# A change to a kernel

A Trainium2 kernel in raw Bass. Each change is traced through the code before it is run; then its result is given, and at the end why.

## The inputs

From the reference program:

~~~python
kernel_name = 'mk_seq_postln_d1_jaxref_r4_5ff36b'
~~~

The reference program's inputs, by name, type and shape:

~~~text
L0_attn_x: float32 [8, 512, 256]
L0_attn_W_disp: float32 [256, 256]
L0_attn_W_val: float32 [256, 256]
L0_attn_rel_pos_emb: float32 [64, 16]
L0_attn_strain_fused_w: float32 [32, 16]
L0_attn_strain_fused_b: float32 [32]
L0_attn_pos_proj_w: float32 [16, 16]
L0_attn_bond_out_w: float32 [1, 16]
L0_attn_damage_out_w: float32 [1, 16]
L0_attn_damage_out_b: float32 [1]
L0_attn_c_proj_w: float32 [256, 256]
L0_ffn_W1: float32 [1024, 256]
L0_ffn_b1: float32 [1024]
L0_ffn_W2: float32 [256, 1024]
L0_ffn_b2: float32 [256]
~~~

## The kernel

This version passes the check below. Parts that the changes do not touch are left out, as marked.

~~~python
import concourse.bass as bass
from concourse import mybir
from concourse.alu_op_type import AluOpType as ALU
from contextlib import ExitStack
ACT = mybir.ActivationFunctionType
AX_X = mybir.AxisListType.X
F32 = mybir.dt.float32
P = 128
B, T, C = 8, 512, 256
NH, HS, BD = 16, 16, 16
W = 64
FF = 4 * C
# ... lines 13 to 15 left out
CC = C // P
TB = T // P
KB = T // W
MS = W // 4
SLOTS = 8
BAND = 2 * W
# ... lines 22 to 27 stand in the diff
def on_vector(w):
    return sum(1 for v in range(w) if v not in POOL_SLOTS)
def on_pool(w):
    return w - on_vector(w)
ND, NP_ = on_vector(W), on_pool(W)
def gelu_groups():
    groups, w = [], 0
    while w < W:
        pair = w not in POOL_SLOTS and w % 4 < 3 and w + 1 not in POOL_SLOTS
# ... lines 37 to 41 left out
def gelus_through(w):
    return sum(1 for first, _ in GELUS if first <= w)
def first_token(w):
    return W - 4 - 4 * (w // 4)
def post_ln_block(nc, xT, x_rows, w_disp, w_valT, relT, strain_wT, strain_b, pos_wT, bond_w, damage_w,
                  damage_b, c_projT, w1T, b1, w2T, b2, out):
    scratch = nc.dram_tensor("band_scratch", (KB, W, NH * BAND), F32, kind="Internal").ap()
    with ExitStack() as ctx:
        def sb(name, *shape):
            return ctx.enter_context(nc.sbuf_tensor(name, list(shape), F32))
        def sem(name):
            return ctx.enter_context(nc.semaphore(name))
        ring = sb("ring", P, SLOTS, HG, T)
        G = sb("G", P, HG, W + T)
        xg = sb("xg", P, CC, T)
        xv = sb("xv", P, CC, W + T)
        lg_sb = sb("lg_sb", P, 2, T)
        L = sb("L", P, TB * HG, 2, W, HPG)
        E_ = sb("E_", P, TB, NH, W)
# ... lines 61 to 63 left out
        o_sb = sb("o_sb", P, 2, C)
        oT_sb = sb("oT_sb", P, 2, CC, P)
        xt = sb("xt", P, TB, C)
        x1T = sb("x1T", P, CC, HALF)
        hT = sb("hT", P, FC, HALF)
        mx = sb("mx", P, TB * NH)
        rden = sb("rden", P, 2, NH)
        stats = sb("stats", P, 2 * TB, 6)
        mv = sb("mv", P, 2 * TB, 2)
        ve = sb("ve", P, 2 * TB)
        rstd = sb("rstd", P, 2 * TB)
        minus_half = sb("minus_half", P, 1)
        Wc = sb("Wc", P, CC, HG, P)
        wv = sb("wv", P, CC, C)
        cp = sb("cp", P, CC, C)
        w1 = sb("w1", P, CC, FF)
        w2 = sb("w2", P, FC, C)
# ... lines 81 to 83 left out
        mask = sb("mask", P, W)
        posb = sb("posb", P, W)
# ... lines 86 to 88 left out
        b2_sb = sb("b2_sb", P, C)
# ... lines 90 to 93 left out
        rel = ring[0:16, 1, 2, 0:W]
        wtmp = hT[:].rearrange("p a b -> p (a b)")
        def ps(name):
            return ctx.enter_context(nc.psum_tensor(name, [P, 512], F32))
        lg_ps = [ps("lg_ps0"), ps("lg_ps1")]
        lt_ps = ps("lt_ps")
# ... lines 100 to 106 stand in the diff
        tern_step, tern_done = sem("tern_step"), sem("tern_done")
        scratch_zero = sem("scratch_zero")
        xg_in, xv_in, xt_in = sem("xg_in"), sem("xv_in"), sem("xt_in")
        g_full, g_evac = sem("g_full"), sem("g_evac")
        diff_dve, diff_pool = sem("diff_dve"), sem("diff_pool")
        gelu_done, slot_used = sem("gelu_done"), sem("slot_used")
        lg_evac = sem("lg_evac")
# ... lines 114 to 120 stand in the diff
        v_full, v_evac = sem("v_full"), sem("v_evac")
        ot_full, ot_evac = sem("ot_full"), sem("ot_evac")
        cp_full, sum_done, stat_done = sem("cp_full"), sem("sum_done"), sem("stat_done")
        aggr_done, ve_done, rstd_done = sem("aggr_done"), sem("ve_done"), sem("rstd_done")
        norm_done = sem("norm_done")
        xt_full, xt_evac, b2_added = sem("xt_full"), sem("xt_evac"), sem("b2_added")
        h_full, h_gelu = sem("h_full"), sem("h_gelu")
        f2_full = sem("f2_full")
        stored = sem("stored")
        def wait(eng, s, n):
# ... lines 131 to 142 stand in the diff
            def load(dst, src, s):
                sp.dma_start(dst, src).then_inc(s, 16)
            load(wd, w_disp.rearrange("(g p) c -> p g c", p=64), loads_a)
            load(xg[:], xT[0].rearrange("(c p) t -> p c t", p=P), xg_in)
            load(rel, relT, loads_a)
            sp.wait_ge(zeros_done, 1)
            for h in range(HPG):
                load(bdiag[16 * h:16 * h + 16, 32 * h:32 * h + 32], strain_wT, loads_a)
                load(ppw[:, h, 0:16], pos_wT, loads_a)
                load(sbias[32 * h:32 * h + 32, :], strain_b.rearrange("(f a) -> f a", a=1), loads_a)
                for kind, src in ((0, bond_w), (1, damage_w)):
                    row = 32 * h + 16 * kind
                    dst = bass.AP(tensor=wlog[:].tensor, offset=row * 128 + 16 * kind + h, ap=[[128, 16], [36, 4], [1, 1]])
                    with nc.allow_non_contiguous_dma(reason="64 weights, once"):
                        load(dst, bass.AP(tensor=src.tensor, offset=0, ap=[[1, 16], [0, 4], [1, 1]]), loads_a)
            load(dbias[:, 0:1], damage_b.partition_broadcast(P), loads_b)
            load(b2_sb[:], b2.partition_broadcast(P), loads_b)
            load(b1_sb[:], b1, loads_b)
            load(wv[:], w_valT.rearrange("(c p) n -> p c n", p=P), loads_b)
            load(cp[:], c_projT.rearrange("(c p) n -> p c n", p=P), loads_b)
            load(w1[:], w1T.rearrange("(c p) n -> p c n", p=P), loads_c)
            load(w2[:], w2T.rearrange("(c p) n -> p c n", p=P), loads_c)
            sp.wait_ge(zeros_done, 2)
            ez = E_[:, :, :, :].rearrange("p a b c -> p (a b c)")
# ... lines 167 to 200 stand in the diff
        def _(act):
            act.wait_ge(loads_b, 80)
            nc.scalar.mul(dbias[:, 1:2], dbias[:, 0:1], 0.5).then_inc(prep_done, 1)
            act.wait_ge(loads_c, 32)
            nc.scalar.activation(wtmp, w1[:].rearrange("p a b -> p (a b)"), ACT.Abs,
                                 accum_out=tern[:, 0:1]).then_inc(tern_sum, 1)
# ... lines 207 to 215 stand in the diff
                        wait(act, diff_pool, NP_ * j + on_pool(w + n))
                        nc.scalar.activation(v, v, ACT.Gelu, bias=posb[:, w:w + 1]).then_inc(gelu_done, 1)
                    else:
# ... lines 219 to 254 stand in the diff
        def strain_operands(w):
            k, lo = W - 1 - w, first_token(w)
            return ring[:, w % SLOTS, :, lo:T], G[:, :, W + lo - k:W + T - k], G[:, :, W + lo:W + T]
        @block.gpsimd
        def _(pool):
            nc.gpsimd.memset(ones[:], 1.0).then_inc(tern_step, 1)
            pool.wait_ge(tern_step, 1)
            nc.gpsimd.affine_select(out=ident[:], in_=ones[:], pattern=[[-1, P]], compare_op=ALU.is_equal, fill=0.0,
                                    base=0, channel_multiplier=1).then_inc(prep_done, 1)
            nc.gpsimd.memset(mask[:], 0.0).then_inc(tern_step, 1)
            pool.wait_ge(tern_step, 2)
            nc.gpsimd.affine_select(out=mask[:], in_=mask[:], pattern=[[1, W]], compare_op=ALU.is_ge, fill=MASKED,
                                    base=1 - W, channel_multiplier=1).then_inc(prep_done, 1)
# ... lines 268 to 312 stand in the diff
            for z in (ring[0:64, 1, 0, 0:P], ring[0:16, 1, 1, 0:P], wlog[:]):
                ins = nc.vector.memset(z, 0.0)
            ins.then_inc(zeros_done, 1)
            nc.vector.memset(E_[:], 0.0).then_inc(zeros_done, 1)
            for z in (G[:, :, 0:W], xv[:, :, 0:W], lg_ps[0][:], lg_ps[1][:]):
                ins = nc.vector.memset(z, 0.0)
            ins.then_inc(zeros_done, 1)
            dve.wait_ge(wc_made, 1)
            for c in range(CC):
                ins = nc.vector.tensor_copy(Wc[:, c, :, :].rearrange("p g n -> p (g n)"), ms_ps[c][:])
            ins.then_inc(wc_made, 1)
            dve.wait_ge(pos_made, 1)
            nc.vector.tensor_scalar(posb[:], lt_ps[:, 0:W], sbias[:, 0:1], None, ALU.add).then_inc(pos_made, 1)
            def ternary():
                def step(ins):
                    steps[0] += 1
                    ins.then_inc(tern_step, 1)
# ... lines 330 to 332 left out
                step(nc.vector.tensor_scalar(tern[:, 2:4], o_ps[:, 0:2], 1.0 / (FF * C), 1e-8, ALU.mult, ALU.max))
                step(nc.vector.reciprocal(tern[:, 4:6], tern[:, 2:4]))
                for n, wt in enumerate((w1, w2)):
                    v = wt[:].rearrange("p a b -> p (a b)")
                    r = wtmp
                    step(nc.vector.tensor_scalar(r, v, tern[:, 4 + n:5 + n], MAGIC, ALU.mult, ALU.add))
                    step(nc.vector.tensor_scalar(r, r, MAGIC, 1.0, ALU.subtract, ALU.min))
                    step(nc.vector.scalar_tensor_tensor(out=r, in0=r, scalar=-1.0, in1=v, op0=ALU.max, op1=ALU.subtract))
                    step(nc.vector.tensor_tensor(v, v, r, ALU.add))
                nc.vector.tensor_copy(tern[:, 6:7], tern[:, 4:5]).then_inc(tern_done, 1)
            def g_copy(j):
                for hg in range(HG):
                    wait(dve, g_full, 4 * j + hg + 1)
                    if hg == 0:
                        wait(dve, diff_pool, NP_ * j)
                        wait(dve, diff_dve, ND * j)
# ... lines 349 to 354 stand in the diff
                                               op1=ALU.subtract).then_inc(diff_dve, 1)
            def logits_out(j, m):
                wait(dve, slot_used, 64 * j + 4 * m + 4)
                wait(dve, lt_full, 16 * j + m - 1)
                nc.vector.tensor_copy(lg_sb[:, m % 2, :], lg_ps[m % 2][:]).then_inc(lg_evac, 1)
            def logits_turned(j, m):
                wait(dve, lt_full, 16 * j + m + 1)
                if m == 0:
                    wait(dve, logit_done, 1 * j)
                nc.vector.tensor_copy(L[:, :, :, 4 * m:4 * m + 4, :].rearrange("p g y w h -> p g y (w h)"),
                                      lt_ps[:].rearrange("p (g y r) -> p g y r", g=TB * HG, y=2)).then_inc(lt_evac, 1)
# ... lines 366 to 489 stand in the diff
            pe.wait_ge(loads_a, 16 * (2 + 5 * HPG))
            pe.wait_ge(zeros_done, 3)
            for c in range(CC):
                for hg in range(HG):
                    ins = nc.tensor.matmul(ms_ps[c][:, hg * P:(hg + 1) * P], wd[:, hg, c * P:(c + 1) * P], bdiag,
                                           start=True, stop=True)
            ins.then_inc(wc_made, 1)
            nc.tensor.matmul(lt_ps[:, 0:W], ppw.rearrange("p h f -> p (h f)"), rel, start=True,
                             stop=True).then_inc(pos_made, 1)
            pe.wait_ge(wc_made, 2)
            def project_g(j, hg):
                if hg == 0:
                    wait(pe, xg_in, 16 * j + 16)
                    wait(pe, pt_evac, 16 * j - 16)
# ... lines 504 to 510 stand in the diff
            def slot_logits(j, w):
                wait(pe, gelu_done, NG * j + gelus_through(w))
                m, s = w // 4, w % 4
                if s == 0:
                    wait(pe, lg_evac, 16 * j + m - 1)
                lo = first_token(w)
                for hg in range(HG):
                    ins = nc.tensor.matmul(lg_ps[m % 2][32 * hg:32 * hg + 32, lo:T], wlog[:, s, :],
                                           ring[:, w % SLOTS, hg, lo:T], start=(s == 0), stop=(s == 3))
                ins.then_inc(slot_used, 1)
            def turn_logits(j, m):
                wait(pe, lg_evac, 16 * j + m + 1)
                wait(pe, lt_evac, 16 * j + m)
                for tb in range(TB):
                    ins = nc.tensor.transpose(lt_ps[:, tb * P:(tb + 1) * P], lg_sb[:, m % 2, tb * P:(tb + 1) * P], ident[:])
# ... lines 526 to 536 stand in the diff
                        ins = nc.tensor.matmul(ms_ps[n % 2][:, i * C:(i + 1) * C], xv[:, c, W * kb:W * kb + P],
# ... lines 538 to 558 stand in the diff
                        ins = nc.tensor.matmul(o_ps[64 * half:64 * half + 64, col:col + VW],
                                               pt_sb[:, n % 2, h, 64 * half:64 * half + 64],
# ... lines 561 to 655 stand in the diff
            for hg in range(HG):
                project_g(0, hg)
            pe.wait_ge(prep_done, 5)
            pe.wait_ge(loads_b, 80)
            batches(pe, body)
def kernel(**inputs):
# ... lines 662 to 689 left out
    result = nc.dram_tensor("out_0", (B, T, C), F32, kind="ExternalOutput").ap()
# ... lines 691 to 693 left out
~~~

## The check

Each version is built for the chip and then run in the instruction-level simulator with its race detector on. The run must end, and the outputs must be finite and agree with the reference within bounds. A version can fail by a data race, a semaphore race, a deadlock, NaN or inf, wrong values, a read of memory that it has not written, or a refusal by the build. The simulator fills memory that was never written with NaN and refuses most reads of bytes that still belong to an earlier tile.

## Change 1, to the kernel above

~~~diff
--- before.py
+++ after.py
@@ -22,6 +22,11 @@
 VW = HS + 1
 FC = FF // P
 HALF = 2 * P
+LEAD = 6
+TANH, COMBINE, MASK, MAXIMUM, EXP = 5, 7, 9, 10, 15
+VALUES = 8
+BANDS = 21
+TURN0, HIDDEN0, FEED0, TURN1, NEXT_G, HIDDEN1 = 41, 43, 49, 53, 54, 59
 MAGIC = 1.5 * 2.0 ** 23
 MASKED = -1e30
 POOL_SLOTS = frozenset(w for w in range(W) if w % 8 in (2, 4, 7))
@@ -100,7 +105,7 @@
         pt_ps = [ps("pt_ps0"), ps("pt_ps1")]
         o_ps = ps("o_ps")
         ms_ps = [ps("ms_ps0"), ps("ms_ps1")]
-        g_ps = [pt_ps[0], pt_ps[1], o_ps, pt_ps[0]]
+        g_ps = [pt_ps[0], pt_ps[1], o_ps, ms_ps[1]]
         loads_a, loads_b, loads_c = sem("loads_a"), sem("loads_b"), sem("loads_c")
         zeros_done, prep_done = sem("zeros_done"), sem("prep_done")
         wc_made, pos_made, tern_sum, tern_tot = sem("wc_made"), sem("pos_made"), sem("tern_sum"), sem("tern_tot")
@@ -114,7 +119,7 @@
         lt_full, lt_evac = sem("lt_full"), sem("lt_evac")
         tanh_done, logit_done, masked = sem("tanh_done"), sem("logit_done"), sem("masked")
         max_done, sub_done, exp_done = sem("max_done"), sem("sub_done"), sem("exp_done")
-        skew_out = sem("skew_out")
+        skew_out = [sem(f"skew_out{i}") for i in range(TB)]
         band_in = [sem(f"band_in{i}") for i in range(4)]
         pt_full, pt_evac, pv_done = sem("pt_full"), sem("pt_evac"), sem("pv_done")
         den_done, o_norm = sem("den_done"), sem("o_norm")
@@ -131,12 +136,13 @@
             if not isinstance(n, int) or n > 0:
                 eng.wait_ge(s, n)
         def batches(eng, body):
-            body(0, main=True, post=False, ahead=True)
-            body(1, main=True, post=True, ahead=True)
+            body(0, main=True, post=False, late=False, ahead=True)
+            body(1, main=True, post=True, late=False, ahead=True)
             with eng.Fori(2, B - 1) as j:
-                body(j, main=True, post=True, ahead=True)
-            body(B - 1, main=True, post=True, ahead=False)
-            body(B, main=False, post=True, ahead=False)
+                body(j, main=True, post=True, late=True, ahead=True)
+            body(B - 1, main=True, post=True, late=True, ahead=False)
+            body(B, main=False, post=True, late=True, ahead=False)
+            body(B + 1, main=False, post=False, late=True, ahead=False)
         block = ctx.enter_context(nc.Block())
         @block.sync
         def _(sp):
@@ -167,34 +173,38 @@
             zdst = scratch.rearrange("k r n -> (k r) n").rearrange("(a p) n -> p a n", p=P)
             for a in range(2):
                 sp.dma_start(zdst[:, 2 * a:2 * a + 2, :], ez.rearrange("p (a n) -> p a n", a=2)).then_inc(scratch_zero, 16)
-            def body(j, main, post, ahead):
+            def body(j, main, post, late, ahead):
                 if ahead:
                     wait(sp, g_full, 4 * j + 4)
                     load(xg[:], xT[bass.ds(j + 1, 1)].rearrange("a (c p) t -> p (a c) t", p=P), xg_in)
-                if not post:
+                if not (post or late):
                     sp.wait_ge(scratch_zero, 32)
                 if post:
                     wait(sp, v_full, 4 * j - 4)
                     load(xv[:, :, W:W + T], xT[bass.ds(j - 1, 1)].rearrange("a (c p) t -> p (a c) t", p=P), xv_in)
+                if late:
+                    sp.wait_ge(scratch_zero, 32)
+                    wait(sp, norm_done, 8 * j - 8)
+                    load(out[bass.ds(j - 2, 1)].rearrange("a (n p) c -> p (a n) c", p=P), xt[:], stored)
+                if post:
                     wait(sp, stored, 16 * j - 16)
                     load(xt[:], x_rows[bass.ds(j - 1, 1)].rearrange("a (n p) c -> p (a n) c", p=P), xt_in)
-                    wait(sp, exp_done, 1 * j)
                     wait(sp, pv_done, 16 * j - 16)
                     for tb in range(TB):
+                        wait(sp, exp_done, 4 * j - 4 + tb + 1)
                         for half in range(2):
                             src = E_[64 * half:64 * half + 64, tb, :, :]
                             dst = bass.AP(tensor=scratch.tensor, offset=(2 * tb + half) * W * NH * BAND + 1,
                                           ap=[[NH * BAND + 1, W], [BAND, NH], [1, W]])
-                            sp.dma_start(dst, src).then_inc(skew_out, 16)
-                    wait(sp, skew_out, 128 * j)
+                            sp.dma_start(dst, src).then_inc(skew_out[tb], 16)
                     for n in range(TB * HG):
                         tb, hg = n // HG, n % HG
+                        if hg == 0:
+                            wait(sp, skew_out[tb], 32 * j)
                         wait(sp, pt_full, 16 * j - 16 + max(n - 3, 0))
                         src = scratch[2 * tb:2 * tb + 2, :, hg * HPG * BAND:(hg + 1) * HPG * BAND]
                         load(band[:, n % 4, :, :].rearrange("p h n -> p (h n)"),
                              src.rearrange("k r n -> (k r) n"), band_in[n % 4])
-                    wait(sp, norm_done, 8 * j)
-                    load(out[bass.ds(j - 1, 1)].rearrange("a (n p) c -> p (a n) c", p=P), xt[:], stored)
             batches(sp, body)
             sp.wait_ge(stored, 16 * B)
         @block.scalar
@@ -207,9 +217,9 @@
             act.wait_ge(tern_sum, 1)
             nc.scalar.activation(wtmp, w2[:].rearrange("p a b -> p (a b)"), ACT.Abs,
                                  accum_out=tern[:, 1:2]).then_inc(tern_sum, 1)
-            def gelus(j, first, last):
+            def gelu(j, step):
                 for w, n in GELUS:
-                    if not first <= w < last:
+                    if w != step:
                         continue
                     v = ring[:, w % SLOTS:w % SLOTS + n, :, first_token(w):T].rearrange("p s g t -> p (s g) t")
                     if w in POOL_SLOTS:
@@ -219,36 +229,34 @@
                         wait(act, diff_dve, ND * j + on_vector(w + n))
                         nc.scalar.activation(v, v, ACT.Gelu).then_inc(gelu_done, 1)
             def hidden_gelu(j, n):
-                wait(act, h_full, 8 * j - 8 + n + 1)
-                if n >= 4:
-                    wait(act, f2_full, 4 * j - 4 + 2)
-                elif n == 0:
-                    wait(act, f2_full, 4 * j - 4)
+                wait(act, h_full, 8 * j + n + 1)
+                if n == 4:
+                    wait(act, f2_full, 4 * j + 2)
+                if n == 0:
+                    wait(act, f2_full, 4 * j)
                 for i in range(2):
                     f = 2 * (n % 4) + i
-                    ins = nc.scalar.activation(hT[:, f, :], ms_ps[(n + 1 + n // 4) % 2][:, i * HALF:(i + 1) * HALF],
+                    ins = nc.scalar.activation(hT[:, f, :], ms_ps[(n + 1) % 2][:, i * HALF:(i + 1) * HALF],
                                                ACT.Gelu, bias=b1_sb[:, f:f + 1])
                 ins.then_inc(h_gelu, 1)
-            def body(j, main, post, ahead):
-                for m in range(MS):
-                    if post and m == 2:
+            def body(j, main, post, late, ahead):
+                for step in range(W):
+                    if main:
+                        gelu(j, step)
+                    if post and step == TANH:
                         wait(act, lt_evac, 16 * j)
                         nc.scalar.activation(L[:, :, 1, :, :], L[:, :, 1, :, :], ACT.Tanh,
                                              bias=dbias[:, 1:2], scale=0.5).then_inc(tanh_done, 1)
-                    if post and m == 4:
+                    if post and step == EXP:
                         wait(act, sub_done, 1 * j)
-                        e = E_[:].rearrange("p a b c -> p (a b c)")
-                        nc.scalar.activation(e, e, ACT.Exp).then_inc(exp_done, 1)
-                    if main:
-                        gelus(j, 4 * m, 4 * m + 2)
-                    if post and m in (12, 14):
-                        hidden_gelu(j, 2 * m - 24)
-                        hidden_gelu(j, 2 * m - 23)
-                    if main:
-                        gelus(j, 4 * m + 2, 4 * m + 4)
-                    if post and m in (12, 14):
-                        hidden_gelu(j, 2 * m - 22)
-                        hidden_gelu(j, 2 * m - 21)
+                        for tb in range(TB):
+                            e = E_[:, tb, :, :].rearrange("p b c -> p (b c)")
+                            nc.scalar.activation(e, e, ACT.Exp).then_inc(exp_done, 1)
+                    for n in range(4):
+                        if post and step == HIDDEN0 + 1 + n + n // 2:
+                            hidden_gelu(j - 1, n)
+                        if post and step == HIDDEN1 + 1 + n:
+                            hidden_gelu(j - 1, 4 + n)
             act.wait_ge(prep_done, 5)
             act.wait_ge(pos_made, 2)
             batches(act, body)
@@ -268,45 +276,45 @@
             nc.gpsimd.memset(minus_half[:], -0.5).then_inc(prep_done, 1)
             nc.gpsimd.memset(V1[:, :, :, HS:VW], 1.0).then_inc(prep_done, 1)
             pool.wait_ge(prep_done, 5)
-            def strains(j, m):
-                for w in range(4 * m, 4 * m + 4):
-                    if w in POOL_SLOTS:
-                        wait(pool, g_evac, 4 * j + 4)
-                        wait(pool, slot_used, 64 * j + w - SLOTS + 1)
-                        out_w, past, now = strain_operands(w)
-                        nc.gpsimd.tensor_tensor(out_w, past, now, ALU.subtract).then_inc(diff_pool, 1)
+            def strain(j, w):
+                if w in POOL_SLOTS:
+                    wait(pool, g_evac, 4 * j + 4)
+                    wait(pool, slot_used, 64 * j + w - SLOTS + 1)
+                    out_w, past, now = strain_operands(w)
+                    nc.gpsimd.tensor_tensor(out_w, past, now, ALU.subtract).then_inc(diff_pool, 1)
             def rstd_of(j, n):
-                wait(pool, ve_done, 8 * j - 8 + n + 1)
+                wait(pool, ve_done, 8 * j + n + 1)
                 nc.gpsimd.tensor_tensor(rstd[:, n:n + 1], ve[:, n:n + 1], minus_half[:], ALU.pow).then_inc(rstd_done, 1)
             def add_b2(j, half):
-                wait(pool, xt_full, 2 * j - 2 + half + 1)
+                wait(pool, xt_full, 2 * j + half + 1)
                 for n in range(2):
                     ins = nc.gpsimd.tensor_tensor(xt[:, 2 * half + n, :], xt[:, 2 * half + n, :], b2_sb[:], ALU.add)
                 ins.then_inc(b2_added, 1)
-            def body(j, main, post, ahead):
-                for m in range(MS):
-                    if post and m == 3:
+            def body(j, main, post, late, ahead):
+                for step in range(W):
+                    if main and step < W - LEAD:
+                        strain(j, step + LEAD)
+                    if ahead and step >= W - LEAD:
+                        strain(j + 1, step + LEAD - W)
+                    if late and step in (3, 4):
+                        rstd_of(j - 2, 3 + step)
+                    if post and step == MASK:
                         wait(pool, logit_done, 1 * j)
                         nc.gpsimd.tensor_tensor(E_[:, 0, :, :], E_[:, 0, :, :],
                                                 mask[:].unsqueeze(1).to_broadcast([P, NH, W]),
                                                 ALU.add).then_inc(masked, 1)
-                    if post and 9 <= m < 13:
-                        rstd_of(j, m - 9)
-                    if post and m == 12:
-                        add_b2(j, 0)
-                    if post and m == 14:
-                        rstd_of(j, 4)
-                        rstd_of(j, 5)
-                        add_b2(j, 1)
-                    if main and m < MS - 1:
-                        strains(j, m + 1)
-                    if ahead and m == MS - 1:
-                        strains(j + 1, 0)
-                    if post and m == MS - 1:
-                        rstd_of(j, 6)
-                        rstd_of(j, 7)
+                    for tb in range(TB):
+                        if post and step == BANDS + 12 + 5 * tb:
+                            rstd_of(j - 1, tb)
+                    if post and step in (FEED0 + 4, FEED0 + 5):
+                        rstd_of(j - 1, step - FEED0)
+                    if post and step == TURN0 + 3:
+                        add_b2(j - 1, 0)
+                    if post and step == TURN1 + 3:
+                        add_b2(j - 1, 1)
             pool.wait_ge(pos_made, 2)
-            strains(0, 0)
+            for w in range(LEAD):
+                strain(0, w)
             batches(pool, body)
         @block.vector
         def _(dve):
@@ -349,6 +357,8 @@
                     nc.vector.tensor_copy(G[:, hg, W:W + T], g_ps[hg][:]).then_inc(g_evac, 1)
                 wait(dve, g_evac, 4 * j + 4)
             def strain(j, w):
+                if w in POOL_SLOTS:
+                    return
                 wait(dve, slot_used, 64 * j + w - SLOTS + 1)
                 out_w, past, now = strain_operands(w)
                 nc.vector.scalar_tensor_tensor(out=out_w, in0=past, scalar=posb[:, w:w + 1], in1=now, op0=ALU.add,
@@ -366,124 +376,128 @@
             e_rows = E_[:].rearrange("p a b c -> p (a b) c")
             def combine(j):
                 wait(dve, tanh_done, 1 * j)
-                wait(dve, skew_out, 128 * j - 128)
+                for tb in range(TB):
+                    wait(dve, skew_out[tb], 32 * j - 32)
                 for h in range(HPG):
                     ins = nc.vector.scalar_tensor_tensor(
                         out=E_[:].rearrange("p a (g h) w -> p (a g) h w", h=HPG)[:, :, h, :], in0=L[:, :, 1, :, h],
                         scalar=-5.0, in1=L[:, :, 0, :, h], op0=ALU.mult, op1=ALU.add)
                 ins.then_inc(logit_done, 1)
-            def less_maximum(j):
+            def maximum(j):
                 wait(dve, masked, 1 * j)
                 nc.vector.tensor_reduce(mx[:], e_rows, AX_X, ALU.max).then_inc(max_done, 1)
+            def less_maximum(j):
                 wait(dve, max_done, 1 * j)
                 nc.vector.tensor_tensor(e_rows, e_rows, mx[:].unsqueeze(2).to_broadcast([P, TB * NH, W]),
                                         ALU.subtract).then_inc(sub_done, 1)
             def values_out(j, n):
-                wait(dve, v_full, 4 * j - 4 + n + 1)
+                wait(dve, v_full, 4 * j + n + 1)
                 nc.vector.tensor_copy(V1[:, 2 * n:2 * n + 2, :, 0:HS].rearrange("p k h d -> p (k h) d"),
                                       ms_ps[n % 2][:].rearrange("p (k d) -> p k d", d=HS)).then_inc(v_evac, 1)
             def band_turned(j, n):
-                wait(dve, pt_full, 16 * j - 16 + n + 1)
-                wait(dve, pv_done, 16 * j - 16 + max(n - 1, 0))
+                wait(dve, pt_full, 16 * j + n + 1)
+                wait(dve, pv_done, 16 * j + max(n - 1, 0))
                 nc.vector.tensor_copy(pt_sb[:, n % 2, :, :].rearrange("p h t -> p (h t)"),
                                       pt_ps[n % 2][:]).then_inc(pt_evac, 1)
             def attention_out(j, tb):
                 o = o_ps[:, 0:NH * VW].rearrange("p (h d) -> p h d", d=VW)
-                wait(dve, pv_done, 16 * j - 16 + 4 * tb + 4)
+                wait(dve, pv_done, 16 * j + 4 * tb + 4)
                 nc.vector.reciprocal(rden[:, tb % 2, :], o[:, :, HS]).then_inc(den_done, 1)
-                wait(dve, den_done, 4 * j - 4 + tb + 1)
-                wait(dve, ot_full, 4 * j - 4 + max(tb - 1, 0))
+                wait(dve, den_done, 4 * j + tb + 1)
+                wait(dve, ot_full, 4 * j + max(tb - 1, 0))
                 nc.vector.tensor_tensor(o_sb[:, tb % 2, :].rearrange("p (h d) -> p h d", d=HS), o[:, :, 0:HS],
                                         rden[:, tb % 2, :].unsqueeze(2).to_broadcast([P, NH, HS]),
                                         ALU.mult).then_inc(o_norm, 1)
             def attention_turned(j, tb):
-                wait(dve, ot_full, 4 * j - 4 + tb + 1)
-                wait(dve, cp_full, 4 * j - 4 + max(tb - 1, 0))
+                wait(dve, ot_full, 4 * j + tb + 1)
+                wait(dve, cp_full, 4 * j + max(tb - 1, 0))
                 nc.vector.tensor_copy(oT_sb[:, tb % 2, :, :].rearrange("p c t -> p (c t)"),
                                       ms_ps[0][:, 0:CC * P]).then_inc(ot_evac, 1)
-            def sum_and_stats(j, n, product, arrived, value):
+            def sum_and_stats(j, n, arrived, value):
                 row = xt[:, n % TB, :]
+                product = ms_ps[1 if n < TB else (n + 1) % 2][:, 0:C]
                 wait(dve, arrived, value)
                 nc.vector.tensor_tensor(row, product, row, ALU.add).then_inc(sum_done, 1)
-                wait(dve, sum_done, 8 * j - 8 + n + 1)
+                wait(dve, sum_done, 8 * j + n + 1)
                 nc.vector.bn_stats(stats[:, n, :], row).then_inc(stat_done, 1)
                 dve.wait_ge(zeros_done, 3)
-                wait(dve, stat_done, 8 * j - 8 + n + 1)
+                wait(dve, stat_done, 8 * j + n + 1)
                 nc.vector.bn_aggr(mv[:, n, :], stats[:, n, :]).then_inc(aggr_done, 1)
-                wait(dve, aggr_done, 8 * j - 8 + n + 1)
+                wait(dve, aggr_done, 8 * j + n + 1)
                 nc.vector.tensor_scalar(ve[:, n:n + 1], mv[:, n, 1:2], EPS, None, ALU.add).then_inc(ve_done, 1)
             def normalise(j, n):
-                wait(dve, rstd_done, 8 * j - 8 + n + 1)
+                wait(dve, rstd_done, 8 * j + n + 1)
                 nc.vector.tensor_scalar(xt[:, n % TB, :], xt[:, n % TB, :], mv[:, n, 0:1], rstd[:, n:n + 1],
                                         ALU.subtract, ALU.mult).then_inc(norm_done, 1)
             def tokens_turned(j, half):
-                wait(dve, xt_full, 2 * j - 2 + half + 1)
+                wait(dve, xt_full, 2 * j + half + 1)
                 if half:
-                    wait(dve, h_full, 8 * j - 8 + 4)
+                    wait(dve, h_full, 8 * j + 4)
+                else:
+                    wait(dve, h_full, 8 * j)
                 nc.vector.tensor_copy(x1T[:].rearrange("p c (n t) -> p n c t", n=2),
-                                      ms_ps[half][:].rearrange("p (n c t) -> p n c t", n=2, c=CC)).then_inc(xt_evac, 1)
-            def body(j, main, post, ahead):
-                for m in range(MS):
-                    if post and m == 0:
+                                      ms_ps[0][:].rearrange("p (n c t) -> p n c t", n=2, c=CC)).then_inc(xt_evac, 1)
+            def body(j, main, post, late, ahead):
+                for step in range(W):
+                    m = step // 4
+                    if ahead and step == W - LEAD:
+                        g_copy(j + 1)
+                    if post and step == 0:
                         logits_out(j - 1, MS - 1)
-                        logits_turned(j - 1, MS - 2)
-                    if post and m == 1:
+                    if main and step % 4 == 0 and m:
+                        logits_out(j, m - 1)
+                    if post and step == COMBINE:
+                        combine(j)
+                    if post and step == 3:
                         logits_turned(j - 1, MS - 1)
-                    if post and m == 2:
-                        combine(j)
-                    if main and m >= 1:
-                        logits_out(j, m - 1)
-                    if main and m >= 2:
-                        logits_turned(j, m - 2)
-                    if post and m == 3:
+                    if main and step % 4 == 3 and m:
+                        logits_turned(j, m - 1)
+                    for n in range(4):
+                        if post and step == VALUES + 2 + 2 * n:
+                            values_out(j - 1, n)
+                    for tb in range(TB):
+                        at = step - BANDS - 5 * tb
+                        if post and 1 <= at < 5:
+                            band_turned(j - 1, 4 * tb + at - 1)
+                        if post and at == 6:
+                            attention_out(j - 1, tb)
+                        if post and at == 8:
+                            attention_turned(j - 1, tb)
+                    if post and step == TURN0 + 1:
+                        tokens_turned(j - 1, 0)
+                    if post and step == TURN1 + 1:
+                        tokens_turned(j - 1, 1)
+                    if main and step < W - LEAD:
+                        strain(j, step + LEAD)
+                    if ahead and step >= W - LEAD:
+                        strain(j + 1, step + LEAD - W)
+                    if post and step == MAXIMUM:
+                        maximum(j)
+                    if post and step == MAXIMUM + 2:
                         less_maximum(j)
-                    if post and m in (4, 5):
-                        values_out(j, 2 * (m - 4))
-                        values_out(j, 2 * (m - 4) + 1)
-                    if ahead and m == MS - 1:
-                        g_copy(j + 1)
-                    todo = [w for w in range(4 * m + 4, 4 * m + 8) if w % W not in POOL_SLOTS]
-                    for i in range(4):
-                        if post and 7 <= m < 11:
-                            band_turned(j, 4 * (m - 7) + i)
-                        if i < len(todo):
-                            w = todo[i]
-                            if main and m < MS - 1:
-                                strain(j, w)
-                            if ahead and m == MS - 1:
-                                strain(j + 1, w - W)
-                        if post and 8 <= m < 12 and i == 1:
-                            attention_turned(j, m - 8)
-                        if post and 8 <= m < 12 and i == 3:
+                    for tb in range(TB):
+                        at = step - BANDS - 5 * tb
+                        if post and at == 11:
                             wait(dve, xt_in, 16 * j)
-                            sum_and_stats(j, m - 8, ms_ps[1][:, 0:C], cp_full, 4 * j - 4 + m - 8 + 1)
-                        if post and 9 <= m < 13 and i == 0:
-                            normalise(j, m - 9)
-                    if post and 7 <= m < 11:
-                        attention_out(j, m - 7)
-                    if post and m == 11:
-                        tokens_turned(j, 0)
-                    if post and m == 13:
+                            sum_and_stats(j - 1, tb, cp_full, 4 * j - 4 + tb + 1)
+                        if post and at == 14:
+                            normalise(j - 1, tb)
+                    if post and step in (FEED0 + 2, FEED0 + 3):
                         wait(dve, b2_added, 2 * j - 1)
-                        sum_and_stats(j, 4, ms_ps[1][:, 0:C], f2_full, 4 * j - 4 + 1)
-                        sum_and_stats(j, 5, ms_ps[0][:, 0:C], f2_full, 4 * j - 4 + 2)
-                        tokens_turned(j, 1)
-                    if post and m == 14:
-                        normalise(j, 4)
-                        normalise(j, 5)
-                    if post and m == 15:
-                        wait(dve, b2_added, 2 * j)
-                        sum_and_stats(j, 6, ms_ps[0][:, 0:C], f2_full, 4 * j - 4 + 3)
-                        sum_and_stats(j, 7, ms_ps[1][:, 0:C], f2_full, 4 * j - 4 + 4)
-                        normalise(j, 6)
-                        normalise(j, 7)
-                    if not post and m == 6:
+                        sum_and_stats(j - 1, step - FEED0 + 2, f2_full, 4 * j - 4 + step - FEED0 - 1)
+                    if post and step in (FEED0 + 6, FEED0 + 7):
+                        normalise(j - 1, step - FEED0 - 2)
+                    if late and step in (1, 2):
+                        wait(dve, b2_added, 2 * j - 2)
+                        sum_and_stats(j - 2, 5 + step, f2_full, 4 * j - 8 + 2 + step)
+                    if late and step in (4, 5):
+                        normalise(j - 2, 2 + step)
+                    if not (post or late) and step == 24:
                         ternary()
                         dve.wait_ge(scratch_zero, 32)
             g_copy(0)
-            for w in range(4):
-                if w not in POOL_SLOTS:
-                    strain(0, w)
+            for w in range(LEAD):
+                strain(0, w)
             batches(dve, body)
         @block.tensor
         def _(pe):
@@ -504,7 +518,7 @@
                 if hg == 2:
                     wait(pe, o_norm, 4 * j - 4)
                 if hg == 3:
-                    wait(pe, g_evac, 4 * j + 1)
+                    wait(pe, sum_done, 8 * j - 8 - 3)
                 for c in range(CC):
                     ins = nc.tensor.matmul(g_ps[hg][:], Wc[:, c, hg, :], xg[:, c, :], start=(c == 0), stop=(c == CC - 1))
                 ins.then_inc(g_full, 1)
@@ -526,11 +540,11 @@
                 ins.then_inc(lt_full, 1)
             def values(j, n):
                 if n == 0:
-                    wait(pe, xv_in, 16 * j)
+                    wait(pe, xv_in, 16 * j + 16)
                 if n < 2:
-                    wait(pe, sum_done, 8 * j - 8)
+                    wait(pe, sum_done, 8 * j)
                 else:
-                    wait(pe, v_evac, 4 * j - 4 + n - 1)
+                    wait(pe, v_evac, 4 * j + n - 1)
                 for i in range(2):
                     kb = 2 * n + i
                     for c in range(CC):
@@ -538,21 +552,21 @@
                                                wv[:, c, :], start=(c == 0), stop=(c == CC - 1))
                 ins.then_inc(v_full, 1)
             def turn_band(j, n, main):
-                wait(pe, band_in[n % 4], 64 * j - 64 + 16 * (n // 4) + 16)
+                wait(pe, band_in[n % 4], 64 * j + 16 * (n // 4) + 16)
                 if n < 2:
-                    wait(pe, g_evac, 4 * j + 4 * main)
+                    wait(pe, g_evac, 4 * j + 4 + 4 * main)
                 else:
-                    wait(pe, pt_evac, 16 * j - 16 + n - 1)
+                    wait(pe, pt_evac, 16 * j + n - 1)
                 for h in range(HPG):
                     ins = nc.tensor.transpose(pt_ps[n % 2][:, h * P:(h + 1) * P], band[:, n % 4, h, :], ident[:])
                 ins.then_inc(pt_full, 1)
             def weigh_values(j, n):
                 tb, hg = n // HG, n % HG
-                wait(pe, pt_evac, 16 * j - 16 + n + 1)
+                wait(pe, pt_evac, 16 * j + n + 1)
                 if n == 0:
-                    wait(pe, v_evac, 4 * j)
+                    wait(pe, v_evac, 4 * j + 4)
                 if hg == 0:
-                    wait(pe, o_norm, 4 * j - 4 + tb)
+                    wait(pe, o_norm, 4 * j + tb)
                 for h in range(HPG):
                     for half in range(2):
                         col = (hg * HPG + h) * VW
@@ -561,95 +575,94 @@
                                                V1[:, 2 * tb + half, hg * HPG + h, :], start=True, stop=True)
                 ins.then_inc(pv_done, 1)
             def turn_attention(j, tb):
-                wait(pe, o_norm, 4 * j - 4 + tb + 1)
+                wait(pe, o_norm, 4 * j + tb + 1)
                 if tb == 0:
-                    wait(pe, v_evac, 4 * j)
+                    wait(pe, v_evac, 4 * j + 4)
                 for c in range(CC):
                     ins = nc.tensor.transpose(ms_ps[0][:, c * P:(c + 1) * P], o_sb[:, tb % 2, c * P:(c + 1) * P], ident[:])
                 ins.then_inc(ot_full, 1)
             def project_attention(j, tb):
-                wait(pe, ot_evac, 4 * j - 4 + tb + 1)
-                wait(pe, sum_done, 8 * j - 8 + tb)
+                wait(pe, ot_evac, 4 * j + tb + 1)
+                wait(pe, sum_done, 8 * j + tb)
                 for c in range(CC):
                     ins = nc.tensor.matmul(ms_ps[1][:, 0:C], oT_sb[:, tb % 2, c, :], cp[:, c, :],
                                            start=(c == 0), stop=(c == CC - 1))
                 ins.then_inc(cp_full, 1)
             def turn_tokens(j, half):
-                wait(pe, norm_done, 8 * j - 8 + 2 * half + 2)
+                wait(pe, norm_done, 8 * j + 2 * half + 2)
                 if half == 0:
-                    wait(pe, ot_evac, 4 * j)
+                    wait(pe, ot_evac, 4 * j + 4)
                 else:
-                    wait(pe, sum_done, 8 * j - 8 + 5)
+                    wait(pe, sum_done, 8 * j + 6)
                 for n in range(2):
                     for c in range(CC):
-                        ins = nc.tensor.transpose(ms_ps[half][:, (n * CC + c) * P:(n * CC + c + 1) * P],
+                        ins = nc.tensor.transpose(ms_ps[0][:, (n * CC + c) * P:(n * CC + c + 1) * P],
                                                   xt[:, 2 * half + n, c * P:(c + 1) * P], ident[:])
                 ins.then_inc(xt_full, 1)
-            def hidden(j, n):
-                if n in (0, 4):
-                    wait(pe, xt_evac, 2 * j - 2 + n // 4 + 1)
-                    wait(pe, sum_done, 8 * j - 8 + (4 if n == 0 else 6))
+            def hidden(j, n, ahead=False):
+                if n % 4 == 0:
+                    wait(pe, xt_evac, 2 * j + n // 4 + 1)
+                    wait(pe, sum_done, 8 * j + (4 if n == 0 else 6))
+                if n == 4 and ahead:
+                    wait(pe, g_evac, 4 * j + 12)
                 if n % 4 >= 2:
-                    wait(pe, h_gelu, 8 * j - 8 + n - 1)
+                    wait(pe, h_gelu, 8 * j + n - 1)
                 for i in range(2):
                     f = 2 * (n % 4) + i
                     for c in range(CC):
-                        ins = nc.tensor.matmul(ms_ps[(n + 1 + n // 4) % 2][:, i * HALF:(i + 1) * HALF],
+                        ins = nc.tensor.matmul(ms_ps[(n + 1) % 2][:, i * HALF:(i + 1) * HALF],
                                                w1[:, c, f * P:(f + 1) * P], x1T[:, c, :],
                                                start=(c == 0), stop=(c == CC - 1))
                 ins.then_inc(h_full, 1)
             def feed_out(j, n):
-                wait(pe, h_gelu, 8 * j - 8 + 4 * (n // 2) + 4)
-                bank = (1, 0, 0, 1)[n]
+                wait(pe, h_gelu, 8 * j + 4 * (n // 2) + 4)
                 for f in range(FC):
-                    ins = nc.tensor.matmul(ms_ps[bank][:, 0:C], hT[:, f, (n % 2) * P:(n % 2 + 1) * P], w2[:, f, :],
+                    ins = nc.tensor.matmul(ms_ps[(n + 1) % 2][:, 0:C], hT[:, f, (n % 2) * P:(n % 2 + 1) * P], w2[:, f, :],
                                            start=(f == 0), stop=(f == FC - 1))
                 ins.then_inc(f2_full, 1)
-            def body(j, main, post, ahead):
-                for m in range(MS):
-                    for s in range(4):
-                        if post and 7 <= m < 11:
-                            turn_band(j, 4 * (m - 7) + s, main)
-                        if main:
-                            slot_logits(j, 4 * m + s)
-                        if s == 1 and post and m == 0:
-                            turn_logits(j - 1, MS - 1)
-                        if s == 1 and main and m >= 1:
-                            turn_logits(j, m - 1)
-                        if post and m in (4, 5) and s in (1, 3):
-                            values(j, 2 * (m - 4) + s // 2)
-                        if post and 7 <= m < 11:
-                            weigh_values(j, 4 * (m - 7) + s)
-                        if post and 8 <= m < 12 and s == 0:
-                            turn_attention(j, m - 8)
-                        if post and 8 <= m < 12 and s == 1:
-                            project_attention(j, m - 8)
-                        if post and m == 11 and s == 3:
-                            turn_tokens(j, 0)
-                        if post and m == 12 and s in (0, 2):
-                            hidden(j, s)
-                            hidden(j, s + 1)
-                        if post and m == 13 and s in (0, 1):
-                            feed_out(j, s)
-                        if post and m == 13 and s == 2:
-                            turn_tokens(j, 1)
-                        if post and m == 13 and s == 3:
-                            hidden(j, 4)
-                            hidden(j, 5)
-                        if post and m == 14 and s == 1:
-                            hidden(j, 6)
-                            hidden(j, 7)
-                        if post and m == 14 and s == 3:
-                            feed_out(j, 2)
-                        if post and m == 15 and s == 1:
-                            feed_out(j, 3)
-                        if ahead and m == 14 and s < 3:
-                            project_g(j + 1, s)
-                        if ahead and m == 15 and s == 0:
-                            project_g(j + 1, 3)
-                    if not post and m == 13:
+            def body(j, main, post, late, ahead):
+                for step in range(W):
+                    for tb in range(TB):
+                        at = step - BANDS - 5 * tb
+                        if post and 0 <= at < 4:
+                            turn_band(j - 1, 4 * tb + at, main)
+                    if main:
+                        slot_logits(j, step)
+                    if post and step == 1:
+                        turn_logits(j - 1, MS - 1)
+                    if main and step % 4 == 1 and step > 4:
+                        turn_logits(j, step // 4 - 1)
+                    for n in range(4):
+                        if post and step == VALUES + 2 * n:
+                            values(j - 1, n)
+                    for tb in range(TB):
+                        at = step - BANDS - 5 * tb
+                        if post and 2 <= at < 6:
+                            weigh_values(j - 1, 4 * tb + at - 2)
+                        if post and at == 7:
+                            turn_attention(j - 1, tb)
+                        if post and at == 9:
+                            project_attention(j - 1, tb)
+                    if post and step == TURN0:
+                        turn_tokens(j - 1, 0)
+                    for n in range(4):
+                        if post and step == HIDDEN0 + n + n // 2:
+                            hidden(j - 1, n)
+                        if post and step == HIDDEN1 + n:
+                            hidden(j - 1, 4 + n, ahead)
+                        if ahead and step == NEXT_G + n:
+                            project_g(j + 1, n)
+                    if post and step in (FEED0, FEED0 + 1):
+                        feed_out(j - 1, step - FEED0)
+                    if post and step == TURN1:
+                        turn_tokens(j - 1, 1)
+                    if post and step == W - 1:
+                        feed_out(j - 1, 2)
+                    if late and step == 0:
+                        feed_out(j - 2, 3)
+                    if not (post or late) and step == 52:
                         pe.wait_ge(tern_done, 1)
-                    if not post and m == 3:
+                    if not (post or late) and step == 12:
                         pe.wait_ge(g_evac, HG)
                         pe.wait_ge(tern_sum, 2)
                         nc.tensor.matmul(o_ps[:, 0:2], ones[:], tern[:, 0:2], start=True, stop=True).then_inc(tern_tot, 1)
~~~

### Trace

1. The diff, hunk by hunk.
- Constants: adds LEAD=6 and a step schedule (BANDS=21, TURN0=41, HIDDEN0=43, FEED0=49, TURN1=53, NEXT_G=54, HIDDEN1=59).
- PSUM: `g_ps[3]` moves from `pt_ps[0]` to `ms_ps[1]`.
- Semaphores: `skew_out` becomes four, one per `tb`.
- `batches`: gains `late` and a trip `body(B + 1, ...)`.
- SP: stores `out[j - 2]`, `exp_done` counts four per batch, and skew and band loads go per `tb`.
- Scalar: per-step gelus, four Exps, and hidden gelus with bank `(n + 1) % 2`.
- GpSimd: per-step strains with lead 6, `rstd_of` and `add_b2` re-timed.
- Vector: per-step body. `maximum` is split off, `tokens_turned` reads `ms_ps[0]` only, and sums 6 and 7 fall in `late`.
- Tensor: helper indices are shifted by one batch, `turn_tokens` writes `ms_ps[0]` for both halves, and the body is re-ordered by step.

2. SP counts. Body 1 (post only) skips `stored` (16*1-16 = 0) and loads xt for batch 0. Body 2 waits `norm_done` 8, which is all of batch 0, stores out[0], then waits `stored` 16 before overwriting xt. Body 9 waits `norm_done` 64 and stores out[7], and the final wait is 16*B = 128. Can xt be overwritten too soon? `wait(sp, stored, 16 * j - 16)` closes that.

3. `skew_out[tb]` takes 32 per batch from two DMAs. The Trainium skill's DMA page warns that only the full count means the data landed. The wait `32 * j` is the full total, and SP waits it before the next batch's pair on the same semaphore, so no later increment can fill it. `combine` waits `32 * j - 32` on all four before rewriting E_. Scratch is rewritten only after `pv_done` 16*j-16. `exp_done` at 4*j-4+tb+1 matches four increments a batch.

4. Does `g_ps[3] = ms_ps[1]` collide? `project_g(j + 1, 3)` at step 57 waits `sum_done` 8*(j+1)-8-3 = 8j-3 = 8(j-1)+5, so sum 4 of batch j-1 has read bank 1. For j=0 the wait is skipped, and `pe.wait_ge(g_evac, HG)` at step 12 covers the reads of batch 0. `hidden(j - 1, 4, ahead)` reuses bank 1 at step 59 after `g_evac` 4(j-1)+12 = 4j+8, all copies of batch j+1. In body 1, `values(0, 1)` has no effective `sum_done` wait. The tensor queue has by then passed `slot_logits(1, 0)`, whose gelu follows strains that follow `g_copy(1)`, and that chain orders it.

5. The late feed. `feed_out` 2 goes to bank 1 at step 63 and `feed_out` 3 to bank 0 at step 0 of the next body. Sums 6 and 7 read `(n + 1) % 2` = 1 and 0, with `f2_full` 4j-8+3 and 4j-8+4. These agree. `b2_added` 2j-2 is both halves of batch j-2.

6. The tensor queue by hand, body j=1 (batch 0), `at = step - BANDS - 5 * tb`, TB = 512//128 = 4.
- `turn_band` at 0..3: steps 21-24, 26-29, 31-34, 36-39.
- `weigh_values` at 2..5: steps 23-26, 28-31, 33-36, 38-41.
- `turn_attention` at 7: steps 28, 33, 38, 43.
- `project_attention` at 9: steps 30, 35, 40, 45.

Vector runs `attention_out` at 6 (27, 32, 37, 42), `attention_turned` at 8 (29, 34, 39, 44) and sums at 11 (32, 37, 42, 47). Band waits: `turn_band` 4 at step 26 needs `pt_evac` 3, from `band_turned` 2 at vector step 24. `weigh_values` 4 at step 28 needs `o_norm` 1, from step 27. Nothing cyclic so far.

7. Next on that queue is `turn_tokens(j - 1, 0)` at TURN0 = 41. It first waits `norm_done` 8*0+2 = 2: normalise 0 and 1 stand at vector steps 35 and 40, and their rstds at GpSimd steps 33 and 38. That is reachable. Then comes `if half == 0: wait(pe, ot_evac, 4 * j + 4)` with the helper's j = 0: `ot_evac` must reach 4. Who makes the fourth increment? Only `attention_turned(0, 3)`, at vector step 44, which waits `ot_full` 3+1 = 4. `ot_full` rises once per `turn_attention`, and the fourth call, `turn_attention(j - 1, 3)`, sits at 21+15+7 = 43 in the same tensor program.

8. Can the tensor engine reach step 43 while waiting at 41? The page on the tensor engine says only LDWEIGHTS is pulled ahead and matmuls stay in program order. The transposes of step 43 are matmuls, and the wait of step 41 stands before them in the tensor stream. With tb 0, 1 and 2 issued at 28, 33 and 38, `ot_evac` stops at 3. The wait needs 4, and the fourth increment depends on an instruction behind the wait. This is a self-dependence with no timing in it.

9. Could an earlier batch have left a surplus in `ot_evac`? Body 0 has post=False and runs no `turn_attention`, so the count enters body 1 at 0. No printed line adds another increment. The removed schedule put `turn_tokens` at m == 11, s == 3, after `turn_attention` of tb 3 at m == 11, s == 0, so its wait was met.

10. A second knot of the same kind: `hidden(j - 1, 0)` at step 43 waits `sum_done` 8*0+4 = 4. Sum 3 needs `cp_full` 4, from `project_attention(0, 3)` at tensor step 45, behind the wait. The five-step spacing of `tb` runs past TURN0 and HIDDEN0 both.

11. Remaining places, briefly. `logits_turned(j, 0)` at step 7 follows `combine` at step 7 in vector order. `feed_out` and `hidden` bank parity match `hidden_gelu` and the sums. The `rstd_of` indices 3+step give 6 and 7 at steps 3 and 4. Left-out lines touch none of the waits in step 7.

12. Weighing. The stall at tensor step 41 of body 1 occurs on every schedule, before any output is stored. Nothing traced earlier shows a race or an unwritten read. The forecast is a deadlock: the tensor engine waits on `ot_evac` 4, and the other engines stop behind it.

Verdict before the run: it deadlocks (chance of passing: 3 in 100).

### Result

The version deadlocked.

~~~text
DeadlockException: Deadlock detected!
simulate(): machine quiescent with 55 timeline(s) still parked — deadlock:
  core 0 I-1184: parked on SemWait { wait: SyncWait { sync_type: semaphore, id: 151, ant_name: Some("ve_done"), wait_mode: sem_ge_imm, wait_value: Some(3), wait_reg: None }, receive_overhead_ns: 35 }
  core 0 I-1965: parked on SemWait { wait: SyncWait { sync_type: semaphore, id: 154, ant_name: Some("xt_full"), wait_mode: sem_ge_imm, wait_value: Some(1), wait_reg: None }, receive_overhead_ns: 7 }
  core 0 I-4340: parked on SemWait { wait: SyncWait { sync_type: semaphore, id: 146, ant_name: Some("ot_evac"), wait_mode: sem_ge_imm, wait_value: Some(4), wait_reg: None }, receive_overhead_ns: 29 }
[cut]
~~~

## Trying a fix

Steps 7 and 10 found it: I-4340 is step 7's `ot_evac` wait for 4. `xt_full` 1 parks `tokens_turned(0, 0)`; `ve_done` 3 parks `rstd_of(0, 2)`. `BANDS` must be at most 19 for both knots; 18 moves the whole chain ahead, keeping every wait.

~~~diff
--- before.py
+++ after.py
@@ -26,5 +26,5 @@
 TANH, COMBINE, MASK, MAXIMUM, EXP = 5, 7, 9, 10, 15
 VALUES = 8
-BANDS = 21
+BANDS = 18
 TURN0, HIDDEN0, FEED0, TURN1, NEXT_G, HIDDEN1 = 41, 43, 49, 53, 54, 59
 MAGIC = 1.5 * 2.0 ** 23
~~~

With 18, the last `turn_attention` stands at step 40, its copy at vector step 41 and `project_attention` at 42, ahead of `hidden` at 43. Sum 3 at vector step 44 needs only slot 43, issued before `hidden`. `turn_band` starts at 18, after the last `values` at 14 and Exp at 15. No count or bank moves. The main risk is a later fault that the early stall hid, such as an unordered bank reuse. Chance of passing: 85 in 100.

The patched version passed the check.

The run confirms that with `BANDS = 18` both knots are gone: the run ends and its outputs agree with the reference; on a chip the patched version was not run. The patch cures the order and drops no wait. It gives up three of the six steps between `EXP` at 15 and the first `turn_band`. "needs only slot 43" is too narrow: sum 3 also waits `cp_full` 4 and `xt_in`.

## Why change 1 failed

The deciding rule is that an engine's wait holds back everything behind it in that engine's stream, so no wait may need an increment that depends on a later instruction there. The Trainium skill's page on TensorE says that matmuls start and complete in program order.

Before the change, tile 3's `turn_attention` and `project_attention` stood at s 0 and 1 of m == 11, ahead of `turn_tokens` at s 3.

A chip would hang too, since the same waits stand in the same streams.

The trace in hindsight. Steps 7 and 8 decided it, and they hold.

Step 10's second knot is real by the code but lay behind the first. No run tested the second alone.

Step 11's "Left-out lines touch none of the waits in step 7" rested on unseen lines.

The trace did not add that the vector engine's own wait at step 42 also precedes `attention_turned(0, 3)` at 44. The first run left the closures in steps 2 to 5 untested for later bodies; the passing run reached them.

To carry over. When a hand-written step schedule is re-timed, compute the last tile's step (`BANDS` + 5 * 3 + offset here) on each engine and check that every wait for all tiles stands after each instruction of its own stream on which its last increment depends, directly or through another engine's stream.
